# A change to a kernel

A Trainium2 kernel in Tile for eight cores. Each change is traced through the code before it is run; then its result is given, and at the end why.

## The inputs

From the reference program:

~~~python
kernel_name = 'mk_sandwich_d1_jaxref_r8_95e8ee'
~~~

The reference program's inputs, by name, type and shape, before any split over the cores:

~~~text
L0_attn_hidden_size: bfloat16 [4, 512, 512]
L0_attn_Wq_c: bfloat16 [192, 512]
L0_attn_bq_c: bfloat16 [192]
L0_attn_Wq_up: bfloat16 [6144, 192]
L0_attn_bq_up: bfloat16 [6144]
L0_attn_Wkv_c: bfloat16 [128, 512]
L0_attn_bkv_c: bfloat16 [128]
L0_attn_Wkv_up: bfloat16 [8192, 64]
L0_attn_bkv_up: bfloat16 [8192]
L0_attn_Wo: bfloat16 [512, 128]
L0_attn_bo: bfloat16 [512]
L0_ffn_w1: bfloat16 [1376, 512]
L0_ffn_w2: bfloat16 [1376, 512]
L0_ffn_w3: bfloat16 [512, 1376]
~~~

## The kernel

This version passes the check below.

~~~python
import contextlib
import numpy as np
import concourse.bass as bass
import concourse.tile as tile
from concourse import mybir
from concourse.masks import make_identity
F32 = mybir.dt.float32
BF16 = mybir.dt.bfloat16
I16 = mybir.dt.int16
I32 = mybir.dt.int32
ALU = mybir.AluOpType
ACT = mybir.ActivationFunctionType
AX = mybir.AxisListType
NF4 = np.array([-1.0, -0.6961928009986877, -0.5250730514526367, -0.39491748809814453, -0.28444138169288635,
                -0.18477343022823334, -0.09105003625154495, 0.0, 0.07958029955625534, 0.16093020141124725,
                0.24611230194568634, 0.33791524171829224, 0.44070982933044434, 0.5626170039176941,
                0.7229568362236023, 1.0], dtype=np.float32)
XS, CS = 32000.0, 16384.0
BOUNDS = ((NF4[:-1] + NF4[1:]) * np.float32(0.5)).astype(np.float32)
STEPS = np.diff(np.rint(NF4.astype(np.float64) * CS))
EPS = 1e-5
SCALE = float(1.0 / np.sqrt(192.0))
ALL8 = ("core_a", "core_b", "hbm")
GROUP = [list(range(8))]
def input_shard_spec():
    return {
        "L0_attn_hidden_size": (("core_a", "core_b"), None, None),
        "L0_attn_Wq_up": (ALL8, None),
        "L0_attn_bq_up": (ALL8,),
        "L0_attn_Wkv_up": (ALL8, None),
        "L0_ffn_w1": (ALL8, None),
        "L0_ffn_w2": (ALL8, None),
        "L0_ffn_w3": (ALL8, None),
    }
def kernel(tc, ins, outs):
    nc = tc.nc
    x_in = ins["L0_attn_hidden_size"]
    wqc, bqc = ins["L0_attn_Wq_c"], ins["L0_attn_bq_c"]
    wqu, bqu = ins["L0_attn_Wq_up"], ins["L0_attn_bq_up"]
    wkc, bkc = ins["L0_attn_Wkv_c"], ins["L0_attn_bkv_c"]
    wku, bku = ins["L0_attn_Wkv_up"], ins["L0_attn_bkv_up"]
    wo, bo = ins["L0_attn_Wo"], ins["L0_attn_bo"]
    w1, w2, w3 = ins["L0_ffn_w1"], ins["L0_ffn_w2"], ins["L0_ffn_w3"]
    out = outs[0]
    with contextlib.ExitStack() as es:
        cst = es.enter_context(tc.sbuf_pool(name="cst", bufs=1))
        wk = es.enter_context(tc.sbuf_pool(name="wk", bufs=2))
        ps_s = es.enter_context(tc.psum_pool(name="ps_s", bufs=2))
        ps_q = es.enter_context(tc.psum_pool(name="ps_q", bufs=1))
        ps_v = es.enter_context(tc.psum_pool(name="ps_v", bufs=1))
        ps_m = es.enter_context(tc.psum_pool(name="ps_m", bufs=1))
        ps_o = es.enter_context(tc.psum_pool(name="ps_o", bufs=1))
        dr = es.enter_context(tc.tile_pool(name="dr", bufs=1, space=bass.MemoryType.DRAM))
        x_sb = cst.tile([128, 4, 512], BF16, name="x_sb")
        xv = x_in[0].rearrange("(t p) d -> p t d", p=128)
        nc.sync.dma_start(out=x_sb[:, 0:2, :], in_=xv[:, 0:2, :])
        wkk = cst.tile([128, 4, 64], BF16, name="wkk")
        wku_h = wku[:, :].rearrange("(h kv r) c -> kv r h c", h=4, kv=2)
        nc.scalar.dma_start(out=wkk[:], in_=wku_h[0])
        wqn = cst.tile([128, 4, 256], BF16, name="wqn")
        wqr = cst.tile([64, 4, 256], BF16, name="wqr")
        nc.vector.memset(wqn[:, :, 192:256], 0.0)
        nc.vector.memset(wqr[:, :, 192:256], 0.0)
        wqu_h = wqu[:, :].rearrange("(h r) c -> r h c", h=4)
        bqu_h = bqu[:].rearrange("(h r o) -> r h o", h=4, o=1)
        nc.sync.dma_start(out=x_sb[:, 2:4, :], in_=xv[:, 2:4, :])
        nc.scalar.dma_start(out=wqn[:, :, 0:192], in_=wqu_h[0:128])
        nc.scalar.dma_start(out=wqr[:, :, 0:192], in_=wqu_h[128:192])
        with nc.allow_non_contiguous_dma(reason="small bias columns"):
            nc.sync.dma_start(out=wqn[:, :, 192:193], in_=bqu_h[0:128])
            nc.sync.dma_start(out=wqr[:, :, 192:193], in_=bqu_h[128:192])
        wkc_sb = cst.tile([128, 512], BF16, name="wkc_sb")
        nc.sync.dma_start(out=wkc_sb[:], in_=wkc[:, :])
        wqc_sb = cst.tile([96, 2, 512], BF16, name="wqc_sb")
        nc.sync.dma_start(out=wqc_sb[:], in_=wqc[:, :].rearrange("(t p) d -> p t d", p=96))
        wa = cst.tile([128, 3, 512], BF16, name="wa")
        nc.vector.memset(wa[:, 2, :], 0.0)
        nc.sync.dma_start(out=wa[:, 0, :], in_=w1[0:128, :])
        nc.sync.dma_start(out=wa[:, 1, :], in_=w2[0:128, :])
        nc.sync.dma_start(out=wa[0:44, 2, :], in_=w1[128:172, :])
        nc.sync.dma_start(out=wa[44:88, 2, :], in_=w2[128:172, :])
        wvv = cst.tile([128, 4, 64], BF16, name="wvv")
        nc.sync.dma_start(out=wvv[:], in_=wku_h[1])
        wb = cst.tile([128, 704], BF16, name="wb")
        nc.vector.memset(wb[:, 640:704], 0.0)
        w3f = w3[:, :].flatten()
        nc.sync.dma_start(out=wb[:, 0:640], in_=w3f[0:81920].rearrange("(p f) -> p f", p=128))
        nc.sync.dma_start(out=wb[0:96, 640:704], in_=w3f[81920:88064].rearrange("(p f) -> p f", p=96))
        bv_sb = cst.tile([32, 128], BF16, name="bv_sb")
        nc.sync.dma_start(out=bv_sb[:], in_=bku[:].rearrange("(h r) -> h r", h=32)[:, 128:256])
        bo_sb = cst.tile([1, 512], BF16, name="bo_sb")
        nc.sync.dma_start(out=bo_sb[:], in_=bo[:].rearrange("(o r) -> o r", o=1))
        wo_sb = cst.tile([128, 4, 128], BF16, name="wo_sb")
        nc.sync.dma_start(out=wo_sb[:], in_=wo[:, :].rearrange("(t p) v -> p t v", p=128))
        own = (nc.sync.partition_id() % 2) * 256
        xo = cst.tile([128, 2, 512], BF16, name="xo")
        nc.sync.dma_start(out=xo[:], in_=x_in[0, bass.ds(own, 256), :].rearrange("(t p) d -> p t d", p=128))
        ident = cst.tile([128, 128], BF16, name="ident")
        make_identity(nc, ident[:])
        bcol = cst.tile([128, 3], BF16, name="bcol")
        with nc.allow_non_contiguous_dma(reason="small bias columns"):
            nc.gpsimd.dma_start(out=bcol[:, 0:1], in_=bkc[:].rearrange("(p o) -> p o", o=1))
            nc.gpsimd.dma_start(out=bcol[:, 1:2], in_=bqc[0:128].rearrange("(p o) -> p o", o=1))
            nc.gpsimd.dma_start(out=bcol[0:64, 2:3], in_=bqc[128:192].rearrange("(p o) -> p o", o=1))
        warm = cst.tile([128, 512], BF16, name="warm")
        nc.vector.memset(warm[:], 0.0)
        eps_t = cst.tile([128, 1], F32, name="eps_t")
        nc.vector.memset(eps_t[:], EPS)
        ones = cst.tile([32, 128], BF16, name="ones")
        nc.vector.memset(ones[:], 1.0)
        kva = cst.tile([128, 4, 65], BF16, name="kva")
        nc.vector.memset(kva[:, :, 64:65], 1.0)
        qc = cst.tile([128, 2, 256], BF16, name="qc")
        nc.vector.memset(qc[64:128, 1, :], 0.0)
        nc.vector.memset(qc[64:65, 1, :], 1.0)
        xT = cst.tile([128, 4, 4, 128], BF16, name="xT")
        mm = cst.tile([128, 2, 512], BF16, name="mm")
        em = [cst.tile([128, 8, 512], BF16, name=f"em{i}") for i in range(2)]
        mv_ = cst.tile([128, 256], BF16, name="mv_")
        ev = cst.tile([128, 8, 256], BF16, name="ev")
        wkT = cst.tile([128, 4, 128], BF16, name="wkT")
        wqT = cst.tile([128, 4, 192], BF16, name="wqT")
        bcolf = cst.tile([128, 3], F32, name="bcolf")
        kvT = cst.tile([128, 512], BF16, name="kvT")
        scr = cst.tile([128, 1], F32, name="scr")
        def warm_up(n):
            pw = ps_o.tile([128, 512], F32, name="pw", tag="o")
            for i in range(n):
                nc.tensor.matmul(out=pw[:], lhsT=warm[:, 0:128], rhs=warm[:], start=(i == 0), stop=(i == n - 1))
        def transposes(srcs, pool=ps_m, tag="m"):
            pt = pool.tile([128, 1024], BF16, name="pt", tag=tag)
            off = 0
            for s in srcs:
                k, m = s.shape
                nc.tensor.transpose(pt[0:m, off:off + k], s, ident[0:k, 0:k])
                off += k
            return pt
        def means(srcs):
            n = len(srcs)
            mv = wk.tile([128, n, 2], F32, name="mv", tag=f"mv{n}")
            for i, src in enumerate(srcs):
                st = wk.tile([128, 6], F32, name="st", tag=f"st{i}")
                nc.vector.bn_stats(out=st[:], in_=src)
                nc.vector.bn_aggr(out=mv[:, i, :], in_=st[:])
            return mv
        def stats(src):
            mv = means([src])
            v = wk.tile([128, 1], F32, name="v")
            nc.vector.tensor_scalar(out=v[:], in0=mv[:, :, 1], scalar1=EPS, scalar2=None, op0=ALU.add)
            hv = wk.tile([128, 1], F32, name="hv")
            yi = wk.tile([128, 1], I32, name="yi")
            nc.vector.tensor_scalar(out=yi[:], in0=v[:].bitcast(I32), scalar1=-0.5, scalar2=float(0x5F3759DF), op0=ALU.mult, op1=ALU.add)
            nc.vector.tensor_scalar(out=hv[:], in0=v[:], scalar1=-0.5, scalar2=None, op0=ALU.mult)
            y = yi[:].bitcast(F32)
            rs = wk.tile([128, 1], F32, name="rs")
            sq = wk.tile([128, 1], F32, name="sq")
            for it in range(2):
                nc.vector.scalar_tensor_tensor(out=sq[:], in0=y, scalar=y, in1=hv[:], op0=ALU.mult, op1=ALU.mult)
                nc.vector.scalar_tensor_tensor(out=rs[:], in0=sq[:], scalar=1.5, in1=y, op0=ALU.add, op1=ALU.mult)
                y = rs[:]
            return mv, rs
        def stats_sqrt(srcs):
            n = len(srcs)
            mv = means(srcs)
            sd = wk.tile([128, n], F32, name="sd", tag=f"sd{n}")
            nc.scalar.activation(out=sd[:], in_=mv[:, :, 1], func=ACT.Sqrt, bias=eps_t[:])
            rs = wk.tile([128, n], F32, name="rs", tag=f"rs{n}s")
            nc.vector.reciprocal(out=rs[:], in_=sd[:])
            return mv, rs
        def normalize(dst, src, mv, rs, i):
            nc.vector.tensor_scalar(out=dst, in0=src, scalar1=mv[:, i, 0:1], scalar2=rs[:, i:i + 1],
                                    op0=ALU.subtract, op1=ALU.mult)
        END = 1e9
        m12 = cst.tile([128, 8, 172], BF16, name="m12")
        m3 = cst.tile([128, 704], BF16, name="m3")
        e12 = cst.tile([128, 8, 8, 172], BF16, name="e12")
        e3 = cst.tile([128, 8, 704], BF16, name="e3")
        am, rc, xi = {}, {}, {}
        wsrc = [wa[:].rearrange("p a (b k) -> p (a b) k", k=64), wb[:].rearrange("p (b k) -> p b k", k=64)]
        def nf4_scale(i):
            src = wsrc[i]
            nb = src.shape[1]
            parts = [(b0, min(nb, b0 + 8)) for b0 in range(0, nb, 8)]
            am[i] = cst.tile([128, nb], F32, name=f"am{i}")
            rc[i] = cst.tile([128, nb], F32, name=f"rc{i}")
            xi[i] = cst.tile([128, nb, 64], I16, name=f"xi{i}")
            for b0, b1 in parts:
                nc.vector.tensor_reduce(out=am[i][:, b0:b1], in_=src[:, b0:b1], axis=AX.X, op=ALU.max, apply_absolute_value=True)
                yield
            nc.vector.tensor_scalar(out=rc[i][:], in0=am[i][:], scalar1=4e-34, scalar2=1.0 / XS, op0=ALU.max, op1=ALU.mult)
            nc.vector.reciprocal(out=rc[i][:], in_=rc[i][:])
            nc.vector.tensor_scalar(out=am[i][:], in0=am[i][:], scalar1=1.0 / CS, scalar2=None, op0=ALU.mult)
            yield
            for b0, b1 in parts:
                nc.vector.tensor_tensor(out=xi[i][:, b0:b1], in0=src[:, b0:b1],
                                        in1=rc[i][:, b0:b1].unsqueeze(2).to_broadcast([128, b1 - b0, 64]), op=ALU.mult)
                yield
        def nf4(i, pool_levels, finish):
            nb = wsrc[i].shape[1]
            n = nb * 64
            xf = xi[i][:].rearrange("p b k -> p (b k)")
            acs, late = {}, None
            for k in sorted(range(15), key=lambda k: k not in pool_levels[:2]):
                w = "p" if k in pool_levels else "d"
                first = w not in acs
                if first:
                    acs[w] = z = cst.tile([128, n], I16, name=f"ac{i}{w}")
                else:
                    z = wk.tile([128, n], I16, name="zz", tag=f"zz{i}{w}")
                up = k >= 7
                nc.vector.tensor_scalar(out=z[:], in0=xf, scalar1=float(BOUNDS[k]) * XS, scalar2=float(STEPS[k]) * (1 if up else -1),
                                        op0=ALU.is_gt if up else ALU.is_le, op1=ALU.mult)
                yield 70 + n // 4
                if late is not None:
                    nc.vector.tensor_tensor(out=acs["d"][:], in0=acs["d"][:], in1=late[:], op=ALU.add)
                    late = None
                    yield 70 + n // 2
                if not first:
                    if w == "p":
                        nc.gpsimd.tensor_tensor(out=acs[w][:], in0=acs[w][:], in1=z[:], op=ALU.add)
                    else:
                        late = z
            if late is not None:
                nc.vector.tensor_tensor(out=acs["d"][:], in0=acs["d"][:], in1=late[:], op=ALU.add)
                yield 70 + n // 2
            nc.vector.tensor_tensor(out=acs["d"][:], in0=acs["d"][:], in1=acs["p"][:], op=ALU.add)
            yield 70 + n // 2
            d = cst.tile([128, nb, 64], BF16, name=f"dq{i}")
            yield from finish(d, lambda b0, b1: nc.vector.tensor_tensor(
                out=d[:, b0:b1], in0=acs["d"][:].rearrange("p (b k) -> p b k", k=64)[:, b0:b1],
                in1=am[i][:, b0:b1].unsqueeze(2).to_broadcast([128, b1 - b0, 64]), op=ALU.mult))
        PEE, ACTE, DVEE = mybir.EngineType.PE, mybir.EngineType.Activation, mybir.EngineType.DVE
        with tc.manual_schedule(engines={PEE, ACTE, DVEE}):
            own_pe = (nc.tensor.partition_id() % 2) * 256
            warm_up(9)
            mv, rs = stats_sqrt([x_sb[:, t, :] for t in range(4)])
            for p in range(2):
                pm = (ps_v if p == 0 else ps_q).tile([128, 2, 2, 128], F32, name="pm", tag="v" if p == 0 else "q")
                for k in range(2):
                    for i in range(2):
                        nc.tensor.matmul(out=pm[:, k, i, 0:64], lhsT=wqn[:, 2 * p + i, 128 * k:128 * k + 128], rhs=wkk[:, 2 * p + i, :], start=True, stop=True)
                for k in range(2):
                    for i in range(2):
                        nc.tensor.matmul(out=pm[:, k, i, 64:128], lhsT=wqr[:, 2 * p + i, 128 * k:128 * k + 128], rhs=ident[0:64, 0:64], start=True, stop=True)
                nc.scalar.copy(out=mm[:, p, :], in_=pm[:].rearrange("p k i c -> p (k i c)"))
            ptk = transposes([wkc_sb[:, 128 * c:128 * c + 128] for c in range(4)])
            nc.scalar.copy(out=wkT[:].rearrange("p c k -> p (c k)"), in_=ptk[:, 0:512])
            warm_up(2)
            scale0 = nf4_scale(0)
            xns = []
            for t in range(4):
                xn = cst.tile([128, 512], BF16, name=f"xn{t}")
                normalize(xn[:], x_sb[:, t, :], mv, rs, t)
                xns.append(xn)
            for t in range(4):
                pool, tag = ((ps_s, "s"), (ps_s, "s"), (ps_v, "v"), (ps_q, "q"))[t]
                pt = transposes([xns[t][:, 128 * c:128 * c + 128] for c in range(4)], pool, tag)
                src = pt[:, 0:512].rearrange("p (c k) -> p c k", c=4)
                (nc.vector.tensor_copy if t == 3 else nc.scalar.copy)(out=xT[:, :, t, :], in_=src)
                if t == 1:
                    ptq = transposes([wqc_sb[:, u, 128 * c:128 * c + 128] for c in range(4) for u in range(2)])
                    nc.vector.tensor_copy(out=wqT[:].rearrange("p c k -> p (c k)"), in_=ptq[:, 0:768])
            nc.scalar.activation(out=scr[:], in_=eps_t[:], func=ACT.Exp)
            nc.vector.tensor_copy(out=bcolf[:, 0:2], in_=bcol[:, 0:2])
            nc.vector.tensor_copy(out=bcolf[0:64, 2:3], in_=bcol[0:64, 2:3])
            for _ in range(4):
                next(scale0)
            warm_up(2)
            pq = ps_q.tile([128, 2, 256], F32, name="pq", tag="q")
            for m in range(2):
                n = 128 - 64 * m
                for c in range(4):
                    nc.tensor.matmul(out=pq[0:n, m, :], lhsT=wqT[:, c, 128 * m:128 * m + n],
                                     rhs=xT[:, c].rearrange("p t k -> p (t k)")[:, bass.ds(own_pe, 256)], start=(c == 0), stop=(c == 3))
            for m in range(2):
                n = 128 - 64 * m
                nc.vector.tensor_scalar(out=qc[0:n, m, :], in0=pq[0:n, m, :], scalar1=bcolf[0:n, 1 + m:2 + m], scalar2=None, op0=ALU.add)
            pk = ps_v.tile([128, 512], F32, name="pk", tag="v")
            for c in range(4):
                nc.tensor.matmul(out=pk[:], lhsT=wkT[:, c, :], rhs=xT[:, c].rearrange("p t k -> p (t k)"), start=(c == 0), stop=(c == 3))
            nc.scalar.activation(out=kvT[:], in_=pk[:], func=ACT.Identity, bias=bcolf[:, 0:1])
            ptv = transposes([wvv[:, 2 * i:2 * i + 2, :].rearrange("p a k -> p (a k)") for i in range(2)])
            nc.vector.tensor_copy(out=mv_[:], in_=ptv[:, 0:256])
            for _ in scale0:
                pass
        with tc.collective(replica_groups=GROUP, shared_outs=[em[0][:], ev[:], em[1][:]], sems=3) as cc:
            s0, s1, s2 = cc.sems
            waits = []
            for dst, src, sem in ((em[0], mm[:, 0, :], s0), (em[1], mm[:, 1, :], s1), (ev, mv_[:], s2)):
                waits.append((sem, cc.remote_dma_broadcast_einops(dst[:], src, remote_sem=sem, repeat="R p f -> S p R f"), dst))
            for sem, inc, dst in waits:
                cc.wait_inc(sem, inc, acquire=[dst[:]])
        def finish_w3(d, scale):
            scale(0, 11)
            w3d = dr.tile([88064], BF16, name="w3d")
            db = d[:].rearrange("p b k -> p (b k)")
            nc.sync.dma_start(out=w3d[0:81920].rearrange("(p f) -> p f", p=128), in_=db[:, 0:640])
            nc.sync.dma_start(out=w3d[81920:88064].rearrange("(p f) -> p f", p=96), in_=db[0:96, 640:704])
            w3n = cst.tile([64, 1376], BF16, name="w3n")
            nc.sync.dma_start(out=w3n[:], in_=w3d[:].rearrange("(p f) -> p f", p=64))
            yield END
            yield END
            yield END
            v3 = m3[:].rearrange("p (t d) -> p t d", t=11)
            nc.vector.memset(v3[:, 10, :], 0.0)
            pt = transposes([w3n[:, 128 * t:128 * t + 128] for t in range(10)])
            nc.vector.tensor_copy(out=m3[:, 0:640], in_=pt[:, 0:640])
            pt = transposes([w3n[:, 1280:1376]])
            nc.vector.tensor_copy(out=v3[0:96, 10, :], in_=pt[0:96, 0:64])
            with tc.collective(replica_groups=GROUP, shared_outs=[e3[:]], sems=1) as cc:
                (r3,) = cc.sems
                i3 = cc.remote_dma_broadcast_einops(e3[:], m3[:], remote_sem=r3, repeat="R p f -> S p R f")
                cc.wait_inc(r3, i3, acquire=[e3[:]])
            yield END
        def finish_w12(d, scale):
            da = d[:].rearrange("p (a b) k -> p a (b k)", a=3)
            v12 = m12[:].rearrange("p (w c) j -> p w c j", w=2)
            for w in range(3):
                scale(8 * w, 8 * w + 8)
                yield END
                if w < 2:
                    pt = transposes([da[:, w, 128 * c:128 * c + 128] for c in range(4)])
                    nc.vector.tensor_copy(out=v12[:, w, :, 0:128], in_=pt[:, 0:512].rearrange("p (c j) -> p c j", c=4))
                else:
                    pt = transposes([da[0:88, 2, 128 * c:128 * c + 128] for c in range(4)])
                    nc.vector.tensor_copy(out=v12[:, :, :, 128:172].rearrange("p w c j -> p c w j"),
                                          in_=pt[:, 0:352].rearrange("p (c w j) -> p c w j", c=4, w=2))
            with tc.collective(replica_groups=GROUP, shared_outs=[e12[:]], sems=1) as cc:
                (r12,) = cc.sems
                i12 = cc.remote_dma_broadcast_einops(e12[:], m12[:], remote_sem=r12, repeat="R p g j -> S p g R j")
                cc.wait_inc(r12, i12, acquire=[e12[:]])
            yield END
        rl = cst.tile([128, 16, 4], F32, name="rl")
        poT = {}
        q, pTs, x, ct = {}, {}, {}, {}
        def att_q(it):
            a, j = divmod(it, 8)
            p, c = divmod(j, 4)
            pq = ps_q.tile([128, 4, 128], F32, name="pqh", tag="q")
            for i in range(4):
                for k in range(2):
                    w = em[p][:, 2 * c + i // 2, 256 * k + 128 * (i % 2):256 * k + 128 * (i % 2) + 128]
                    nc.tensor.matmul(out=pq[:, i, :], lhsT=w, rhs=qc[:, k, 128 * a:128 * a + 128], start=(k == 0), stop=(k == 1))
            q[it] = wk.tile([128, 512], BF16, name="qT")
            nc.scalar.copy(out=q[it][:], in_=pq[:].rearrange("p a k -> p (a k)"))
        def att_s(it, k2):
            if k2 == 0:
                pTs[it] = wk.tile([128, 4, 512], BF16, name="pT")
            s = ps_s.tile([128, 2, 512], F32, name="s", tag="s")
            for k in range(2):
                c = 2 * k2 + k
                nc.tensor.matmul(out=s[:, k, :], lhsT=kvT[:, 128 * c:128 * c + 128], rhs=q[it][:], start=True, stop=True)
            nc.scalar.activation(out=pTs[it][:, 2 * k2:2 * k2 + 2, :], in_=s[:], func=ACT.Exp, scale=SCALE)
        def att_v(it):
            pv = ps_v.tile([128, 4, 65], F32, name="pv", tag="v")
            for i in range(4):
                for c in range(4):
                    nc.tensor.matmul(out=pv[:, i, :], lhsT=pTs[it][:, c, 128 * i:128 * i + 128], rhs=kva[:, c, :],
                                     start=(c == 0), stop=(c == 3))
            nc.vector.reciprocal(out=rl[:, it, :], in_=pv[:, :, 64])
            x[it] = wk.tile([128, 4, 64], BF16, name="cx")
            nc.vector.tensor_tensor(out=x[it][:], in0=pv[:, :, 0:64], in1=rl[:, it, :].unsqueeze(2).to_broadcast([128, 4, 64]), op=ALU.mult)
        def att_t(it):
            pt = transposes([x[it][:, 2 * i:2 * i + 2, :].rearrange("p a k -> p (a k)") for i in range(2)])
            ct[it] = wk.tile([128, 2, 128], BF16, name="ct")
            nc.vector.tensor_copy(out=ct[it][:].rearrange("p a k -> p (a k)"), in_=pt[:, 0:256])
        def att_c(it):
            a, j = divmod(it, 8)
            p, c = divmod(j, 4)
            if j == 0:
                poT[a] = ps_o.tile([128, 128], F32, name="po", tag="o")
            for i in range(2):
                w = ev[:, 2 * c + i, 128 * p:128 * p + 128]
                nc.tensor.matmul(out=poT[a][:], lhsT=w, rhs=ct[it][:, i, :], start=(j == 0 and i == 0), stop=(j == 7 and i == 1))
        x1 = cst.tile([128, 2, 512], F32, name="x1")
        x2T = cst.tile([128, 2, 4, 128], BF16, name="x2T")
        woT = cst.tile([128, 512], BF16, name="woT")
        bvs = cst.tile([128, 1], F32, name="bvs")
        def small_weights():
            pt = transposes([wo_sb[:, t, :] for t in range(4)])
            nc.vector.tensor_copy(out=woT[:], in_=pt[:, 0:512])
            pb = ps_m.tile([128, 512], F32, name="pb", tag="m")
            nc.tensor.matmul(out=pb[:, 0:1], lhsT=bv_sb[:], rhs=ones[0:32, 0:1], start=True, stop=True)
            nc.vector.tensor_copy(out=bvs[:], in_=pb[:, 0:1])
        def att_out(a):
            oT = wk.tile([128, 128], BF16, name="oT")
            nc.vector.tensor_scalar(out=oT[:], in0=poT[a][:], scalar1=bvs[:], scalar2=None, op0=ALU.add)
            yield END
            pa = ps_q.tile([128, 512], F32, name="pa", tag="q")
            nc.tensor.matmul(out=pa[:], lhsT=oT[:], rhs=woT[:], start=True, stop=False)
            nc.tensor.matmul(out=pa[:], lhsT=ones[0:1, :], rhs=bo_sb[:], start=False, stop=True)
            yield END
            mv, rs = stats(pa[:])
            z = wk.tile([128, 512], F32, name="z")
            nc.vector.scalar_tensor_tensor(out=z[:], in0=pa[:], scalar=rs[:], in1=xo[:, a, :],
                                           op0=ALU.mult, op1=ALU.add)
            yield END
            c1 = wk.tile([128, 1], F32, name="c1")
            nc.vector.tensor_tensor(out=c1[:], in0=mv[:, 0, 0:1], in1=rs[:], op=ALU.mult)
            mv, rs = stats(z[:])
            xn = wk.tile([128, 512], BF16, name="xn")
            normalize(xn[:], z[:], mv, rs, 0)
            nc.gpsimd.tensor_scalar(out=x1[:, a, :], in0=z[:], scalar1=c1[:], scalar2=None, op0=ALU.subtract)
            yield END
            pt = transposes([xn[:, 128 * c:128 * c + 128] for c in range(4)])
            nc.scalar.copy(out=x2T[:, a].rearrange("p c k -> p (c k)"), in_=pt[:, 0:512])
            yield END
        v12 = e12[:].rearrange("p (w c) r j -> p w c (r j)", w=2)
        v3 = e3[:].rearrange("p r (t d) -> p r t d", t=11)
        def gate_up(a):
            hT[a] = cst.tile([128, 11, 128], BF16, name=f"hT{a}")
            for t2 in range(6):
                nt = 2 if t2 < 5 else 1
                rows = 128 if t2 < 5 else 96
                pg = ps_s.tile([128, 2, 2, 128], F32, name="pg", tag="s")
                for i in range(nt):
                    t = 2 * t2 + i
                    for u in range(2):
                        for c in range(4):
                            nc.tensor.matmul(out=pg[0:rows, u, i, :], lhsT=v12[:, u, c, 128 * t:128 * t + rows], rhs=x2T[:, a, c, :],
                                             start=(c == 0), stop=(c == 3))
                sg = wk.tile([128, 2, 128], F32, name="sg")
                sl = (slice(0, rows), slice(0, nt))
                gate, up = pg[0:rows, 0, 0:nt, :], pg[0:rows, 1, 0:nt, :]
                nc.scalar.activation(out=sg[sl], in_=gate, func=ACT.Tanh, scale=0.5)
                nc.vector.scalar_tensor_tensor(out=sg[sl], in0=sg[sl], scalar=1.0, in1=gate, op0=ALU.add, op1=ALU.mult)
                nc.vector.scalar_tensor_tensor(out=hT[a][0:rows, 2 * t2:2 * t2 + nt, :], in0=sg[sl], scalar=0.5, in1=up, op0=ALU.mult, op1=ALU.mult)
                yield
        def down(a):
            pd = ps_v.tile([128, 512], F32, name="pd", tag="v")
            for k in range(11):
                rows = 128 if k < 10 else 96
                nc.tensor.matmul(out=pd[:], lhsT=hT[a][0:rows, k, :], rhs=v3[0:rows, :, k, :], start=(k == 0), stop=(k == 10))
            return pd
        outv = out[:, :, :].rearrange("b s d -> (b s) d").rearrange("(r t p) d -> t p r d", r=8, t=2)
        def send(a, pd):
            mv, rs = stats_sqrt([pd[:]])
            y = wk.tile([128, 512], F32, name="y")
            res = [cst.tile([128, 8, 256], BF16, name=f"res{a}{i}") for i in range(2)]
            for i in range(2):
                cs = slice(256 * i, 256 * i + 256)
                normalize(y[:, cs], pd[:, cs], mv, rs, 0)
                nc.vector.tensor_tensor(out=fin[a][i][:], in0=y[:, cs], in1=x1[:, a, cs], op=ALU.add)
            with tc.collective(replica_groups=GROUP, shared_outs=[r[:] for r in res], sems=2) as cc:
                inc = [cc.remote_dma_broadcast_einops(res[i][:], fin[a][i][:], remote_sem=cc.sems[i], repeat="R p f -> S p R f") for i in range(2)]
                for i in range(2):
                    cc.wait_inc(cc.sems[i], inc[i], acquire=[res[i][:]])
            for i in range(2):
                (nc.sync if i == 0 else nc.scalar).dma_start(out=outv[a, :, :, 256 * i:256 * i + 256], in_=res[i][:])
        hT = {}
        fin = [[cst.tile([128, 256], BF16, name=f"fin{a}{i}") for i in range(2)] for a in range(2)]
        lanes = [[nf4(0, (0, 2, 4, 6, 8, 10, 12), finish_w12)], [nf4(1, (0, 2, 4, 6, 8, 9, 10, 12, 14), finish_w3)]]
        carry = [0.0]
        def advance(budget):
            budget += carry[0]
            for lane in lanes:
                while budget > 0 and lane:
                    t = next(lane[0], None)
                    if t is None:
                        lane.pop()
                    elif t == END:
                        budget -= 500
                        break
                    else:
                        budget -= t
            carry[0] = min(0.0, budget)
        with tc.manual_schedule(engines={PEE, ACTE, DVEE}):
            att_q(0)
            att_s(0, 0)
            pt = ps_m.tile([128, 1024], BF16, name="pt", tag="m")
            for c in range(4):
                nc.tensor.transpose(pt[:, 64 * c:64 * c + 64], kvT[0:64, 128 * c:128 * c + 128], ident[0:64, 0:64])
            nc.vector.tensor_copy(out=kva[:, :, 0:64], in_=pt[:, 0:256].rearrange("p (c k) -> p c k", c=4))
            att_q(1)
            att_s(0, 1)
            advance(3000)
            for it in range(15):
                att_s(it + 1, 0)
                if it < 14:
                    att_q(it + 2)
                if it > 0:
                    att_t(it - 1)
                att_v(it)
                att_s(it + 1, 1)
                if it > 0:
                    att_c(it - 1)
                if it == 1:
                    for _ in nf4_scale(1):
                        pass
                if it == 2:
                    small_weights()
                if it == 8:
                    ao0 = att_out(0)
                    next(ao0)
                if it >= 13:
                    next(ao0)
                if it != 1:
                    advance(1400)
            g0, ao1 = gate_up(0), att_out(1)
            att_t(14)
            att_v(15)
            next(ao0)
            att_c(14)
            next(ao0)
            att_t(15)
            next(g0)
            att_c(15)
            next(ao1)
            next(g0)
            next(ao1)
            next(g0)
            next(ao1)
        with tc.manual_schedule(engines={PEE}):
            next(ao1)
            for _ in g0:
                pass
            next(ao1)
            for _ in gate_up(1):
                pass
            nc.scalar.activation(out=scr[:], in_=hT[1][:, 9, 0:1], func=ACT.Sqrt, scale=0.0, bias=eps_t[:])
            for lane in lanes:
                for g in lane:
                    for _ in g:
                        pass
            pd0 = down(0)
            send(0, pd0)
            pd1 = down(1)
            send(1, pd1)
~~~

## The check

Each version is built for the chip and then run in the instruction-level simulator with its race detector on. The run must end, and the outputs must be finite and agree with the reference within bounds. A version can fail by a data race, a semaphore race, a deadlock, NaN or inf, wrong values, a read of memory that it has not written, or a refusal by the build. The simulator fills memory that was never written with NaN and refuses most reads of bytes that still belong to an earlier tile. Tile gives a tile its slot at its first write; tiles of one tag take their slots in the order in which the code first writes them, while other ready work may be reordered; a deadlock over slots is found when the kernel is built.

## Change 1, to the kernel above

~~~diff
--- before.py
+++ after.py
@@ -143,22 +143,31 @@
                 nc.vector.bn_stats(out=st[:], in_=src)
                 nc.vector.bn_aggr(out=mv[:, i, :], in_=st[:])
             return mv
-        def stats(src):
-            mv = means([src])
+        def stats(src, res):
+            mv = wk.tile([128, 1, 2], F32, name="mv", tag="mv1")
+            st = wk.tile([128, 6], F32, name="st", tag="st0")
+            nc.vector.bn_stats(out=st[:], in_=src)
+            yield 600
+            nc.vector.bn_aggr(out=mv[:, 0, :], in_=st[:])
+            yield 75
             v = wk.tile([128, 1], F32, name="v")
             nc.vector.tensor_scalar(out=v[:], in0=mv[:, :, 1], scalar1=EPS, scalar2=None, op0=ALU.add)
+            yield 70
             hv = wk.tile([128, 1], F32, name="hv")
             yi = wk.tile([128, 1], I32, name="yi")
             nc.vector.tensor_scalar(out=yi[:], in0=v[:].bitcast(I32), scalar1=-0.5, scalar2=float(0x5F3759DF), op0=ALU.mult, op1=ALU.add)
             nc.vector.tensor_scalar(out=hv[:], in0=v[:], scalar1=-0.5, scalar2=None, op0=ALU.mult)
+            yield 140
             y = yi[:].bitcast(F32)
             rs = wk.tile([128, 1], F32, name="rs")
             sq = wk.tile([128, 1], F32, name="sq")
             for it in range(2):
                 nc.vector.scalar_tensor_tensor(out=sq[:], in0=y, scalar=y, in1=hv[:], op0=ALU.mult, op1=ALU.mult)
+                yield 130
                 nc.vector.scalar_tensor_tensor(out=rs[:], in0=sq[:], scalar=1.5, in1=y, op0=ALU.add, op1=ALU.mult)
+                yield 70
                 y = rs[:]
-            return mv, rs
+            res += [mv, rs]
         def stats_sqrt(srcs):
             n = len(srcs)
             mv = means(srcs)
@@ -192,7 +201,7 @@
             nc.vector.tensor_scalar(out=am[i][:], in0=am[i][:], scalar1=1.0 / CS, scalar2=None, op0=ALU.mult)
             yield
             for b0, b1 in parts:
-                nc.vector.tensor_tensor(out=xi[i][:, b0:b1], in0=src[:, b0:b1],
+                (nc.gpsimd if i or b0 == 0 else nc.vector).tensor_tensor(out=xi[i][:, b0:b1], in0=src[:, b0:b1],
                                         in1=rc[i][:, b0:b1].unsqueeze(2).to_broadcast([128, b1 - b0, 64]), op=ALU.mult)
                 yield
         def nf4(i, pool_levels, finish):
@@ -263,8 +272,8 @@
             nc.scalar.activation(out=scr[:], in_=eps_t[:], func=ACT.Exp)
             nc.vector.tensor_copy(out=bcolf[:, 0:2], in_=bcol[:, 0:2])
             nc.vector.tensor_copy(out=bcolf[0:64, 2:3], in_=bcol[0:64, 2:3])
-            for _ in range(4):
-                next(scale0)
+            next(scale0)
+            next(scale0)
             warm_up(2)
             pq = ps_q.tile([128, 2, 256], F32, name="pq", tag="q")
             for m in range(2):
@@ -280,6 +289,8 @@
                 nc.tensor.matmul(out=pk[:], lhsT=wkT[:, c, :], rhs=xT[:, c].rearrange("p t k -> p (t k)"), start=(c == 0), stop=(c == 3))
             nc.scalar.activation(out=kvT[:], in_=pk[:], func=ACT.Identity, bias=bcolf[:, 0:1])
             ptv = transposes([wvv[:, 2 * i:2 * i + 2, :].rearrange("p a k -> p (a k)") for i in range(2)])
+            for _ in range(2):
+                next(scale0)
             nc.vector.tensor_copy(out=mv_[:], in_=ptv[:, 0:256])
             for _ in scale0:
                 pass
@@ -315,16 +326,18 @@
         def finish_w12(d, scale):
             da = d[:].rearrange("p (a b) k -> p a (b k)", a=3)
             v12 = m12[:].rearrange("p (w c) j -> p w c j", w=2)
-            for w in range(3):
+            for w in range(2):
                 scale(8 * w, 8 * w + 8)
-                yield END
-                if w < 2:
-                    pt = transposes([da[:, w, 128 * c:128 * c + 128] for c in range(4)])
-                    nc.vector.tensor_copy(out=v12[:, w, :, 0:128], in_=pt[:, 0:512].rearrange("p (c j) -> p c j", c=4))
-                else:
-                    pt = transposes([da[0:88, 2, 128 * c:128 * c + 128] for c in range(4)])
-                    nc.vector.tensor_copy(out=v12[:, :, :, 128:172].rearrange("p w c j -> p c w j"),
-                                          in_=pt[:, 0:352].rearrange("p (c w j) -> p c w j", c=4, w=2))
+                yield 600
+            yield END
+            pt = transposes([da[:, w, 128 * c:128 * c + 128] for w in range(2) for c in range(4)])
+            nc.vector.tensor_copy(out=v12[:, :, :, 0:128], in_=pt[:].rearrange("p (w c j) -> p w c j", w=2, c=4))
+            scale(16, 24)
+            yield 1200
+            yield END
+            pt = transposes([da[0:88, 2, 128 * c:128 * c + 128] for c in range(4)])
+            nc.vector.tensor_copy(out=v12[:, :, :, 128:172].rearrange("p w c j -> p c w j"),
+                                  in_=pt[:, 0:352].rearrange("p (c w j) -> p c w j", c=4, w=2))
             with tc.collective(replica_groups=GROUP, shared_outs=[e12[:]], sems=1) as cc:
                 (r12,) = cc.sems
                 i12 = cc.remote_dma_broadcast_einops(e12[:], m12[:], remote_sem=r12, repeat="R p g j -> S p g R j")
@@ -379,25 +392,34 @@
         def small_weights():
             pt = transposes([wo_sb[:, t, :] for t in range(4)])
             nc.vector.tensor_copy(out=woT[:], in_=pt[:, 0:512])
+            yield END
             pb = ps_m.tile([128, 512], F32, name="pb", tag="m")
             nc.tensor.matmul(out=pb[:, 0:1], lhsT=bv_sb[:], rhs=ones[0:32, 0:1], start=True, stop=True)
             nc.vector.tensor_copy(out=bvs[:], in_=pb[:, 0:1])
-        def att_out(a):
+            yield END
+        def att_out(a, late):
             oT = wk.tile([128, 128], BF16, name="oT")
             nc.vector.tensor_scalar(out=oT[:], in0=poT[a][:], scalar1=bvs[:], scalar2=None, op0=ALU.add)
             yield END
-            pa = ps_q.tile([128, 512], F32, name="pa", tag="q")
+            pa = (ps_q if late else ps_m).tile([128, 512], F32, name="pa", tag="q" if late else "m")
             nc.tensor.matmul(out=pa[:], lhsT=oT[:], rhs=woT[:], start=True, stop=False)
             nc.tensor.matmul(out=pa[:], lhsT=ones[0:1, :], rhs=bo_sb[:], start=False, stop=True)
-            yield END
-            mv, rs = stats(pa[:])
+            if not late:
+                pas = wk.tile([128, 512], F32, name="pas")
+                nc.vector.tensor_copy(out=pas[:], in_=pa[:])
+                pa = pas
+            yield END
+            r = []
+            yield from stats(pa[:], r)
+            mv, rs = r
             z = wk.tile([128, 512], F32, name="z")
-            nc.vector.scalar_tensor_tensor(out=z[:], in0=pa[:], scalar=rs[:], in1=xo[:, a, :],
-                                           op0=ALU.mult, op1=ALU.add)
-            yield END
+            nc.vector.scalar_tensor_tensor(out=z[:], in0=pa[:], scalar=rs[:], in1=xo[:, a, :], op0=ALU.mult, op1=ALU.add)
+            yield 660
             c1 = wk.tile([128, 1], F32, name="c1")
             nc.vector.tensor_tensor(out=c1[:], in0=mv[:, 0, 0:1], in1=rs[:], op=ALU.mult)
-            mv, rs = stats(z[:])
+            r = []
+            yield from stats(z[:], r)
+            mv, rs = r
             xn = wk.tile([128, 512], BF16, name="xn")
             normalize(xn[:], z[:], mv, rs, 0)
             nc.gpsimd.tensor_scalar(out=x1[:, a, :], in0=z[:], scalar1=c1[:], scalar2=None, op0=ALU.subtract)
@@ -412,7 +434,8 @@
             for t2 in range(6):
                 nt = 2 if t2 < 5 else 1
                 rows = 128 if t2 < 5 else 96
-                pg = ps_s.tile([128, 2, 2, 128], F32, name="pg", tag="s")
+                pool, tag = ((ps_s, "s"), (ps_s, "s"), (ps_o, "o"))[t2 % 3]
+                pg = pool.tile([128, 2, 2, 128], F32, name="pg", tag=tag)
                 for i in range(nt):
                     t = 2 * t2 + i
                     for u in range(2):
@@ -449,21 +472,24 @@
                 (nc.sync if i == 0 else nc.scalar).dma_start(out=outv[a, :, :, 256 * i:256 * i + 256], in_=res[i][:])
         hT = {}
         fin = [[cst.tile([128, 256], BF16, name=f"fin{a}{i}") for i in range(2)] for a in range(2)]
-        lanes = [[nf4(0, (0, 2, 4, 6, 8, 10, 12), finish_w12)], [nf4(1, (0, 2, 4, 6, 8, 9, 10, 12, 14), finish_w3)]]
+        lanes = [nf4(0, (0, 2, 4, 6, 8, 10, 12), finish_w12), nf4(1, (0, 2, 4, 6, 8, 10, 12), finish_w3)]
         carry = [0.0]
-        def advance(budget):
+        def advance(budget, final=False):
             budget += carry[0]
-            for lane in lanes:
-                while budget > 0 and lane:
-                    t = next(lane[0], None)
-                    if t is None:
-                        lane.pop()
-                    elif t == END:
-                        budget -= 500
-                        break
-                    else:
-                        budget -= t
+            norms, live = (list(chains) if len(lanes) < 2 or final else []), list(lanes)
+            while budget > 0 and (norms or live):
+                for some, all_ in ((norms, chains), (live, lanes)):
+                    if some:
+                        t = next(some[0], None)
+                        if t is None:
+                            all_.remove(some.pop(0))
+                        elif t == END:
+                            some.pop(0)
+                            budget -= 150
+                        else:
+                            budget -= t
             carry[0] = min(0.0, budget)
+        chains = []
         with tc.manual_schedule(engines={PEE, ACTE, DVEE}):
             att_q(0)
             att_s(0, 0)
@@ -473,7 +499,10 @@
             nc.vector.tensor_copy(out=kva[:, :, 0:64], in_=pt[:, 0:256].rearrange("p (c k) -> p c k", c=4))
             att_q(1)
             att_s(0, 1)
-            advance(3000)
+            scale1, small = nf4_scale(1), small_weights()
+            advance(2000)
+            for _ in range(3):
+                next(scale1)
             for it in range(15):
                 att_s(it + 1, 0)
                 if it < 14:
@@ -485,43 +514,51 @@
                 if it > 0:
                     att_c(it - 1)
                 if it == 1:
-                    for _ in nf4_scale(1):
+                    for _ in scale1:
                         pass
-                if it == 2:
-                    small_weights()
+                if it in (2, 3):
+                    next(small)
                 if it == 8:
-                    ao0 = att_out(0)
+                    ao0 = att_out(0, False)
                     next(ao0)
-                if it >= 13:
+                if it == 9:
                     next(ao0)
-                if it != 1:
-                    advance(1400)
-            g0, ao1 = gate_up(0), att_out(1)
+                if it == 9:
+                    chains.append(ao0)
+                advance(1000 if it in (1, 9) else 1500)
+            g0, g1, ao1 = gate_up(0), gate_up(1), att_out(1, True)
+            def norm(budget):
+                while budget > 0:
+                    t = next(ao1)
+                    if t == END:
+                        return
+                    budget -= t
             att_t(14)
             att_v(15)
-            next(ao0)
             att_c(14)
-            next(ao0)
+            while chains:
+                advance(1000, True)
+            next(g0)
             att_t(15)
             next(g0)
             att_c(15)
-            next(ao1)
+            norm(END)
             next(g0)
-            next(ao1)
-            next(g0)
-            next(ao1)
-        with tc.manual_schedule(engines={PEE}):
-            next(ao1)
-            for _ in g0:
-                pass
-            next(ao1)
-            for _ in gate_up(1):
-                pass
+            norm(END)
+            for _ in range(3):
+                norm(900)
+                next(g0)
+                advance(400)
+            norm(END)
+            advance(1400)
+            norm(END)
+            for i in range(6):
+                next(g1)
+                advance(1400)
+            for lane in list(lanes):
+                for _ in lane:
+                    pass
             nc.scalar.activation(out=scr[:], in_=hT[1][:, 9, 0:1], func=ACT.Sqrt, scale=0.0, bias=eps_t[:])
-            for lane in lanes:
-                for g in lane:
-                    for _ in g:
-                        pass
             pd0 = down(0)
             send(0, pd0)
             pd1 = down(1)
~~~

### Trace

1. Hunks in order.
- `stats` becomes a generator that returns through `res`. It keeps the tags `mv1` and `st0` and the names v, hv, yi, rs, sq.
- `nf4_scale` moves the multiply into `xi` to GpSimd for all of i=1 and for b0==0 of i=0.
- The `scale0` steps are split 2+2+rest.
- `finish_w12` puts eight transposes in one `ps_m` bank and reorders its yields.
- `small_weights` becomes a generator. `att_out` gains `late`, with `pa` in `ps_m` plus an SBUF copy `pas`, or in `ps_q`.
- `gate_up` puts every third `pg` on tag "o".
- `lanes`, `advance` and `chains` are rewritten, and `pool_levels` of i=1 shrinks.
- The last schedule block is merged into the one that fixes the order of PE, ACT and DVE.

2. `stats`. Each next step follows its producer in one generator, and `res += [mv, rs]` runs before `mv, rs = r`. Could another user take the slots midway? `ao0` is exhausted by `while chains` before the first step of `ao1`, and `stats_sqrt([pd[:]])` comes later still. In one chain mv and rs are written twice with two buffers, and `c1` reads the first pair before the second `stats`. That closes it.

3. GpSimd multiply. Operands are `src` (bf16, SBUF), `rc` (F32, SBUF) and `xi` (I16, SBUF). No PSUM is touched, which is the restriction the Trainium skill (PSUM page) places on GpSimd. Any rounding difference in the int16 conversion would be about one part in 32000, against level gaps above 0.07. The readers `in0=xf` take the whole tile, so Tile orders them behind both engines' writes.

4. `scale0` yields 3 reduces, 1 reciprocal group and 3 multiplies: seven. Two plus two consume the reduces and the group, and the final loop consumes three. `rc` is written before any multiply. Fine.

5. `nf4_scale(1)`: nb=11 gives two parts, so two reduces, one group and two multiplies. Three `next(scale1)` calls follow `advance(2000)`, and the rest run at it==1. Could lane 1 start earlier, when `xi[1]` does not exist? Lane 1 is reached only after lane 0 yields END. Lane 0 with n=1536 costs at least 15·454 + 8·838 = 13514 before any END. The budget granted before it==1 finishes the scale is 2000+1500 = 3500. Lane 1 therefore starts long after `xi[1]` is written.

6. `pool_levels` for i=1: levels 0 and 2 sort first, so `acs["p"]` starts with 0; eight levels go to "d". Both accumulators exist before the final add. The partial sums consist of steps totalling at most 16384 on each side of zero, so int16 holds them.

7. `finish_w12`: eight 128-column bf16 transposes fill 1024 columns, 2048 bytes, exactly one bank. `pt[:]` splits as 2·4·128 = 1024, matching `v12[:, :, :, 0:128]`. `scale(16, 24)` precedes the second transposes, and both m12 regions (0:128 and 128:172) are written before the collective.

8. Is e12 filled, in the order of the code, before `gate_up(0)` reads it? Cumulative budget after it=8 is 15000. Lane 0 spends 13514+600+600 and reaches its first END at 14864. At it=9 it transposes, scales and yields 1200; at it=10 it yields END; at it=11 it emits the collective; at it=12 it is removed. The first `next(g0)` comes after it=14 and after `while chains`.

9. `small`: woT at it=2, bvs at it=3; `ao0` first reads bvs at it=8. Good.

10. `ao0`: at it=8 `att_c(7)` closes poT[0], then oT reads it. At it=9 `att_c(8)` starts poT[1] in the single "o" slot, whose last reader is already emitted. `pa` then takes "m" and is copied at once to `pas`, before the yield, so no later transpose waits for the chain. Its size of 512 F32 is one bank.

11. `advance` and termination: from it=13 `len(lanes) < 2`, so `ao0` runs. An END pops only the local list; exhaustion removes from `chains`. Negative carry is repaid by 1000 per call, so `while chains` ends, and x2T[:,0] is written by then.

12. Tail counts. `ao1` yields END (oT), END (pa), eight numbers, 660, eight numbers, END (xn), END (x2T). The first two `norm(END)` take two ENDs. `norm(900)` takes 600+75+70+140+130; then 70+130+70+660; then 600+75+70+140+130. The next `norm(END)` takes 70, 130, 70 and the xn END; the last takes the x2T copy. No StopIteration is met, and g1 starts after it. g0 is stepped 1+1+1+3 = 6 times, g1 six: every hT block is written before `down`.

13. Slot deadlock in the fixed order? The first `pg` on "o" is t2=2, the third `next(g0)`, which follows the `norm(END)` that reads poT[1]. The late `pa` takes "q" after the last `pqh`, and its readers in `stats` and `z` precede no other "q" writer. Every `pt` on "m" is copied before the next write to "m". `pd1` on "v" follows the normalizes of `pd0`. Each slot's releasing instruction therefore stands earlier on its queue.

14. Merged block: does fixing ACT order trap `send`? The ACT-issued store of `res[1]` waits for every core's broadcast; those depend on `fin`, computed earlier from pd0. The Sqrt of `send(1)` stands behind it, and no core needs that Sqrt to complete the first exchange. It costs delay only. `for lane in list(lanes)` drains whatever is left of lane 1 before `down` reads e3. No printed line places `cc.wait_inc` on an engine.

15. Space: `cst` adds to about 149 KB, and `wk` to about 48 KB with the new `pas` (2·2048). Near 197000 bytes against roughly 208 KiB usable (212992), so more than 5 KiB remains. PSUM stays at 4+1+1+1+1 = 8 banks.

16. Weighing: no fault was found. The riskiest new access is `pg` on tag "o" at t2=2, closed by the `norm(END)` before it that reads `poT[1]`; next is the e12 read, closed by the budget count in step 8. The residual doubt is collectives inside a block that also fixes ACT and DVE, though the w12 exchange is emitted under such a block too. The forecast is that it passes.

Verdict before the run: it passes the check (chance of passing: 83 in 100).

### Result

The version passed the check.

## Why change 1 passed

A near version read memory that it had not written, or went out of bounds:

~~~text
concourse.bass_interp.WorkerFailure: Worker process crashed during simulation: 1 (exit code 1), 2 (exit code 1), 3 (exit code 1), 4 (exit code 1), 5 (exit code 1), 6 (exit code 1), 7 (exit code 1)
Worker 1 raised RuntimeError: Attempt to read data for sbuf tensor x2T_344 (id: 57) accessed memory that's uninitialized
(The other workers' errors are in this exception's `raised`, and on stderr.)
~~~

From that version to this one (the hunks that bear on the fault; 5 others are left out):

~~~diff
--- before.py
+++ after.py
@@ -469,9 +473,9 @@
         hT = {}
         fin = [[cst.tile([128, 256], BF16, name=f"fin{a}{i}") for i in range(2)] for a in range(2)]
-        lanes = [nf4(0, (0, 2, 4, 6, 8, 10, 12), finish_w12), nf4(1, (0, 2, 4, 6, 8, 9, 10, 12, 14), finish_w3)]
+        lanes = [nf4(0, (0, 2, 4, 6, 8, 10, 12), finish_w12), nf4(1, (0, 2, 4, 6, 8, 10, 12), finish_w3)]
         carry = [0.0]
-        def advance(budget):
+        def advance(budget, final=False):
             budget += carry[0]
-            norms, live = list(chains), list(lanes)
+            norms, live = (list(chains) if len(lanes) < 2 or final else []), list(lanes)
             while budget > 0 and (norms or live):
                 for some, all_ in ((norms, chains), (live, lanes)):
@@ -520,28 +524,39 @@
                 if it == 9:
                     next(ao0)
-                if it == 10:
+                if it == 9:
                     chains.append(ao0)
-                advance(600 if it in (1, 9) else 1400)
-            g0, ao1 = gate_up(0), att_out(1, True)
+                advance(1000 if it in (1, 9) else 1500)
+            g0, g1, ao1 = gate_up(0), gate_up(1), att_out(1, True)
+            def norm(budget):
+                while budget > 0:
+                    t = next(ao1)
+                    if t == END:
+                        return
+                    budget -= t
             att_t(14)
             att_v(15)
             att_c(14)
+            while chains:
+                advance(1000, True)
             next(g0)
             att_t(15)
             next(g0)
             att_c(15)
-            next(ao1)
-        with tc.manual_schedule(engines={PEE}):
+            norm(END)
             next(g0)
-            for t in ao1:
-                if t == END:
-                    next(g0, None)
+            norm(END)
+            for _ in range(3):
+                norm(900)
+                next(g0)
+                advance(400)
+            norm(END)
+            advance(1400)
+            norm(END)
+            for i in range(6):
+                next(g1)
+                advance(1400)
             for lane in list(lanes):
                 for _ in lane:
                     pass
-            for _ in g0:
-                pass
-            for _ in gate_up(1):
-                pass
             nc.scalar.activation(out=scr[:], in_=hT[1][:, 9, 0:1], func=ACT.Sqrt, scale=0.0, bias=eps_t[:])
             pd0 = down(0)
~~~

The easiest place to break is the first `next(g0)`: `gate_up(0)` reads `rhs=x2T[:, a, c, :]` with a=0, and only the end of `att_out(0)` writes that slice. The chain now moves on a shared budget, so its end is not tied to any loop trip. The passing version places `while chains:` with `advance(1000, True)` before `next(g0)`. A chain leaves `chains` only when its generator is exhausted, which is after the `x2T` copy.

The near version lacked that loop and its tail made no `advance` call, so the chain had only the five calls of trips 10 to 14, 1400 each, 7000 in all, shared step by step with a lane. The numbered steps alone cost 1285 + 660 + 1285 = 3230. An `END` drops the chain for the rest of its call, so the `xn` `END` had to come by trip 13, within four calls and 5600, for the copy to follow in trip 14. The count below takes the near version's unprinted lines as in the passing one. A numbered lane step costs at least 70 + 704 // 4 = 246, an `END` 150 and an exhausted lane nothing; lane 0 has three `END` yields, and lane 1 has none before 15 * 246 + 6 * 422 = 6222. So 17 chain steps and 16 lane steps need at least 3230 + 450 + 12 * 246 = 6632, more than 5600. By this count the copy was never emitted, and `gate_up(0)` read `x2T[:, 0]` unwritten. The message names `x2T_344` as uninitialized. It prints no slice, but in the near version `for t in ao1` runs to its end, which writes a=1, before `gate_up(1)` starts, so the slice is a=0. The rule comes from the check and the message: the simulator refuses a matmul whose `rhs` holds bytes that were never written.

The trace in hindsight. The forecast was right. Step 11 decided it: `while chains` drains the chain, so x2T[:,0] exists before the first `gate_up(0)` block. The recounts agree: 13514 and 14864 for lane 0, 15000 after it=8, six steps each for `g0` and `g1`, and the `norm` splits in step 12. Step 16 ranks `pg` on tag "o" as the riskiest access, although the near version failed on the order that step 11 closes. Step 14 left open on which engine, if any, `cc.wait_inc` stands. By default that call executes nothing and holds no engine; later accesses to the acquired buffers wait. The pass settles in the simulator the doubt about collectives emitted inside the block that fixes ACT and DVE order; a chip was not run.

To carry over. When a producer becomes a generator paced by a shared budget, find the line that exhausts it before the first reader of its output; a budget sum that only usually reaches the end is no such line.
